# A change to a kernel

A Trainium2 kernel in Tile for eight cores. Each change is traced through the code before it is run; then its result is given, and at the end why.

## The reference

~~~python
import numpy as np
import jax
import jax.numpy as jnp
def _softmax(x, axis=-1):
    return jax.nn.softmax(x, axis=axis)
def _gelu(x):
    return jax.nn.gelu(x, approximate=True)
def _silu(x):
    return jax.nn.silu(x)
def _sigmoid(x):
    return jax.nn.sigmoid(x)
def _layernorm(x, axis=-1, eps=1e-05):
    m = jnp.mean(x, axis=axis, keepdims=True)
    v = jnp.var(x, axis=axis, keepdims=True)
    return (x - m) / jnp.sqrt(v + eps)
def _scatter_add(tgt, idx, src, axis=0):
    return tgt.at[idx].add(src)
def _segment_sum(src, seg, n):
    return jax.ops.segment_sum(src, seg, n)
kernel_name = 'mk_conv_preact_d1_conv_nhwc512_r2_c3d0ce'
def setup_float32(seed: int=0):
    np.random.seed(seed)
    _w = jnp.asarray
    def _rec_inputs():
        import jax
        import jax.numpy as jnp
        _gk = jax.random.key(0)
        x = -0.0003957 + 1 * jax.random.normal(jax.random.fold_in(_gk, 1), (8, 56, 56, 256), jnp.float32)
        return x
    x = _rec_inputs()
    def _L0_conv_setup():
        import jax, jax.numpy as jnp
        import numpy as np
        DIM = 256
        HEADS = 8
        HEAD_DIM = DIM // HEADS
        N_WIN = 7
        TOPK = 4
        SCALE = DIM ** (-0.5)
        def _grid2seq(t, rs):
            B, C, H, W = t.shape
            rh, rw = (H // rs[0], W // rs[1])
            t = t.reshape(B, HEADS, HEAD_DIM, rh, rs[0], rw, rs[1])
            t = t.transpose(0, 1, 3, 5, 4, 6, 2)
            return (t.reshape(B, HEADS, rh * rw, rs[0] * rs[1], HEAD_DIM), rh, rw)
        def _seq2grid(t, rh, rw, rs):
            B, m, nreg, _, d = t.shape
            t = t.reshape(B, m, rh, rw, rs[0], rs[1], d)
            t = t.transpose(0, 1, 6, 2, 4, 3, 5)
            return t.reshape(B, m * d, rh * rs[0], rw * rs[1])
        key = jax.random.key(0)
        ks = jax.random.split(key, 7)
        B, H, W = (8, 56, 56)
        x = jax.random.normal(ks[0], (B, H, W, DIM), dtype=jnp.float32)
        qkv_w = jax.random.normal(ks[1], (3 * DIM, DIM), dtype=jnp.float32) * DIM ** (-0.5)
        qkv_b = jnp.zeros((3 * DIM,), dtype=jnp.float32)
        lepe_w = jax.random.normal(ks[2], (DIM, 1, 3, 3), dtype=jnp.float32) * 0.1
        lepe_b = jnp.zeros((DIM,), dtype=jnp.float32)
        out_w = jax.random.normal(ks[3], (DIM, DIM), dtype=jnp.float32) * DIM ** (-0.5)
        out_b = jnp.zeros((DIM,), dtype=jnp.float32)
        return {'x': x, 'qkv_w': qkv_w, 'qkv_b': qkv_b, 'lepe_w': lepe_w, 'lepe_b': lepe_b, 'out_w': out_w, 'out_b': out_b}
    _L0_conv_all = _L0_conv_setup()
    _L0_conv_in = {k: v for k, v in _L0_conv_all.items() if k in ('qkv_w', 'qkv_b', 'lepe_w', 'lepe_b', 'out_w', 'out_b')}
    del _L0_conv_all
    return {'x': x, 'L0_conv_qkv_w': _L0_conv_in['qkv_w'], 'L0_conv_qkv_b': _L0_conv_in['qkv_b'], 'L0_conv_lepe_w': _L0_conv_in['lepe_w'], 'L0_conv_lepe_b': _L0_conv_in['lepe_b'], 'L0_conv_out_w': _L0_conv_in['out_w'], 'L0_conv_out_b': _L0_conv_in['out_b']}
def reference_float32(x, L0_conv_qkv_w, L0_conv_qkv_b, L0_conv_lepe_w, L0_conv_lepe_b, L0_conv_out_w, L0_conv_out_b):
    import jax
    import jax.numpy as jnp
    def _L0_conv_ref(x, qkv_w, qkv_b, lepe_w, lepe_b, out_w, out_b):
        import jax, jax.numpy as jnp
        import numpy as np
        DIM = 256
        HEADS = 8
        HEAD_DIM = DIM // HEADS
        N_WIN = 7
        TOPK = 4
        SCALE = DIM ** (-0.5)
        def _grid2seq(t, rs):
            B, C, H, W = t.shape
            rh, rw = (H // rs[0], W // rs[1])
            t = t.reshape(B, HEADS, HEAD_DIM, rh, rs[0], rw, rs[1])
            t = t.transpose(0, 1, 3, 5, 4, 6, 2)
            return (t.reshape(B, HEADS, rh * rw, rs[0] * rs[1], HEAD_DIM), rh, rw)
        def _seq2grid(t, rh, rw, rs):
            B, m, nreg, _, d = t.shape
            t = t.reshape(B, m, rh, rw, rs[0], rs[1], d)
            t = t.transpose(0, 1, 6, 2, 4, 3, 5)
            return t.reshape(B, m * d, rh * rs[0], rw * rs[1])
        xc = x.transpose(0, 3, 1, 2)
        N, C, H, W = xc.shape
        rs = (H // N_WIN, W // N_WIN)
        qkv = jnp.einsum('nchw,oc->nohw', xc, qkv_w) + qkv_b[None, :, None, None]
        q, k, v = jnp.split(qkv, 3, axis=1)
        def pool(t):
            t = t.reshape(N, C, N_WIN, rs[0], N_WIN, rs[1])
            return t.mean(axis=(3, 5))
        q_r = jax.lax.stop_gradient(pool(q)).transpose(0, 2, 3, 1).reshape(N, N_WIN * N_WIN, C)
        k_r = jax.lax.stop_gradient(pool(k)).reshape(N, C, N_WIN * N_WIN)
        a_r = q_r @ k_r
        _, idx_r = jax.lax.top_k(a_r, TOPK)
        idx_r = jnp.broadcast_to(idx_r[:, None], (N, HEADS, N_WIN * N_WIN, TOPK))
        qs, rh, rw = _grid2seq(q, rs)
        ks_, _, _ = _grid2seq(k, rs)
        vs, _, _ = _grid2seq(v, rs)
        bsz, nh, kv_nreg, kv_rsz, hd = ks_.shape
        q_nreg = qs.shape[2]
        idx = idx_r[:, :, :, :, None, None]
        key_g = jnp.take_along_axis(ks_[:, :, None], idx, axis=3)
        val_g = jnp.take_along_axis(vs[:, :, None], idx, axis=3)
        key_g = key_g.reshape(bsz, nh, q_nreg, TOPK * kv_rsz, hd)
        val_g = val_g.reshape(bsz, nh, q_nreg, TOPK * kv_rsz, hd)
        attn = jnp.einsum('bhnqd,bhnkd->bhnqk', qs * SCALE, key_g)
        attn = jax.nn.softmax(attn, axis=-1)
        out = jnp.einsum('bhnqk,bhnkd->bhnqd', attn, val_g)
        out = _seq2grid(out, rh, rw, rs)
        lepe = jax.lax.conv_general_dilated(v, lepe_w, window_strides=(1, 1), padding='SAME', feature_group_count=DIM, dimension_numbers=('NCHW', 'OIHW', 'NCHW'))
        lepe = lepe + lepe_b[None, :, None, None]
        out = out + lepe
        out = jnp.einsum('nchw,oc->nohw', out, out_w) + out_b[None, :, None, None]
        return out.transpose(0, 2, 3, 1)
    def _gn(v, G=32, eps=1e-05):
        B_, H_, W_, C_ = v.shape
        g = v.reshape(B_, H_, W_, G, C_ // G)
        m = jnp.mean(g, axis=(1, 2, 4), keepdims=True)
        s = jnp.var(g, axis=(1, 2, 4), keepdims=True)
        return ((g - m) / jnp.sqrt(s + eps)).reshape(v.shape)
    def _ln_c(v, eps=1e-06):
        m = jnp.mean(v, axis=-1, keepdims=True)
        s = jnp.var(v, axis=-1, keepdims=True)
        return (v - m) / jnp.sqrt(s + eps)
    def _ln_t(v, eps=1e-05):
        m = jnp.mean(v, axis=-1, keepdims=True)
        s = jnp.var(v, axis=-1, keepdims=True)
        return (v - m) / jnp.sqrt(s + eps)
    def _to_tokens(v):
        B_, H_, W_, C_ = v.shape
        return v.reshape(B_, H_ * W_, C_)
    def _from_tokens(t, like):
        return t.reshape(like.shape)
    x = x + _L0_conv_ref(_gn(x), L0_conv_qkv_w, L0_conv_qkv_b, L0_conv_lepe_w, L0_conv_lepe_b, L0_conv_out_w, L0_conv_out_b)
    return x
_drawn_inputs = setup_float32
def setup_float32(seed=0):
    import zlib
    import numpy as np
    out = dict(_drawn_inputs(seed))
    spreads = {'L0_conv_qkv_b': (0.0, 0.1), 'L0_conv_lepe_b': (0.0, 0.1), 'L0_conv_out_b': (0.0, 0.1)}
    factors = {}
    for name, (base, spread) in spreads.items():
        noise = np.random.default_rng([zlib.crc32(name.encode()), seed]).standard_normal(out[name].shape)
        drawn = base * np.exp(spread * noise) if base else spread * noise
        out[name] = jnp.asarray(drawn.astype(out[name].dtype))
    for name, factor in factors.items():
        out[name] = (out[name] * factor).astype(out[name].dtype)
    return out
def setup_inputs():
    return {k: jnp.asarray(v).astype(jnp.bfloat16) for k, v in setup_float32(0).items()}
def reference(**inputs):
    out = reference_float32(**{k: v.astype(jnp.float32) for k, v in inputs.items()})
    return jax.tree.map(lambda v: v.astype(jnp.bfloat16), out)
~~~

## The kernel

This version passes the check below. Parts that the changes do not touch are left out, as marked.

~~~python
from contextlib import ExitStack
import numpy as np
import ml_dtypes
import concourse.bass as bass
from concourse import mybir
from concourse.libnrt import PhysicalAddress, logical_to_physical_core_id, get_dma_mask_from_physical
bf = mybir.dt.bfloat16
f32 = mybir.dt.float32
i32 = mybir.dt.int32
u32 = mybir.dt.uint32
ET = mybir.EngineType
AF = mybir.ActivationFunctionType
ALU = mybir.AluOpType
AX = mybir.AxisListType
REC = 386
def input_shard_spec():
    return {"x": (("core_a", "core_b", "hbm"), None, None, None)}
def kernel(tc, ins, outs):
    nc = tc.nc
    PE, V, A, G, SP = nc.tensor, nc.vector, nc.scalar, nc.gpsimd, nc.sync
    x = ins["x"]
    qkv_w, qkv_b = ins["L0_conv_qkv_w"], ins["L0_conv_qkv_b"]
    lepe_w, lepe_b = ins["L0_conv_lepe_w"], ins["L0_conv_lepe_b"]
    out_w, out_b = ins["L0_conv_out_w"], ins["L0_conv_out_b"]
    out = outs[0]
    outf = out[:, :, :, :].rearrange("b h w c -> b (h w) c")
    cb = np.zeros((128, 128 + 8 + 128 + 32), np.float32)
    for c in range(96):
        cb[c, 264 + c % 32] = 1.0
    cb[:, :128] = np.eye(128)
    for p in range(112):
        cb[p, 128 + (p % 14) // 2] = 1.0 / 64
    cb[:, 136:264] = 1.0
    cf = np.zeros((128, 258), np.float32)
    for p in range(128):
        cf[p, (p // 8) * 8:(p // 8) * 8 + 8] = 1.0 / 392
    cf[:, 128:256] = np.eye(128)
    for p in range(128):
        cf[p, 256 + (p // 32) % 2] = 1.0
    cb_d = nc.inline_tensor(cb.astype(ml_dtypes.bfloat16), name="cb_const")
    cf_d = nc.inline_tensor(cf, name="cf_const")
    with tc.sbuf_pool(name="sb", bufs=1) as p, tc.tile_pool(name="dr", bufs=1, space=bass.MemoryType.DRAM) as dp, ExitStack() as es:
        pro = es.enter_context(ExitStack())
        pp0 = pro.enter_context(tc.psum_pool(name="ps0", bufs=1))
        banks = [pp0.tile([128, 512], f32, name=f"B{i}")[:] for i in range(8)]
        S, O, M = [], [], []
        VD = dp.tile([2, 128, 3364], bf, name="VD")
        cbt = p.tile([128, 296], bf, name="cbt")
        cft = p.tile([128, 258], f32, name="cft")
        x_sb = [p.tile([112, 4, 256], bf, name=f"x{s}") for s in range(7)]
        w_sb = p.tile([128, 6, 256], bf, name="w_sb")
        NXL = 5
        XL = [p.tile([128, 2, 4, 580], bf, name=f"XL{i}") for i in range(NXL)]
        XA = XL[0][:].rearrange("p e g x -> p (e g x)")
        WT = XA[:, 0:1536].rearrange("p (h c) -> p h c", h=2)
        wo_sb = XA[:, 1536:2048].rearrange("p (k c) -> p k c", k=2)
        brow = XA[0:1, 2048:3328]
        iexp = XA[0:49, 3328:3524].rearrange("p (r k) -> p r k", k=4)
        lwx = p.tile([96, 8, 3], bf, name="lwx")
        NDR = 4
        R = [dp.tile([8, 448, 256], bf, name=f"R{s}") if s < NDR else p.tile([112, 7, 1024], bf, name=f"R{s}") for s in range(7)]
        R2 = [dp.tile([8, 448, 256], bf, name=f"R2{s}") for s in range(7)]
        bad_me = p.tile([16, 16], f32, name="bad_me")
        bad_all = p.tile([16, 8, 16], f32, name="bad_all")
        xf = x[:, :, :, :].rearrange("b h w c -> (b h w) c")
        A.dma_start(out=cbt[:], in_=cb_d[:, :])
        A.dma_start(out=brow[0:1, 1024:1280], in_=out_b[:].unsqueeze(0))
        for s in range(7):
            SP.dma_start(out=x_sb[s][:], in_=xf[448 * s:448 * s + 448, :].rearrange("(p t) c -> p t c", t=4))
        SP.dma_start(out=w_sb[:], in_=qkv_w[:, :].rearrange("(k p) c -> p k c", p=128))
        SP.dma_start(out=cft[:], in_=cf_d[:, :])
        SP.dma_start(out=wo_sb, in_=out_w[:, :].rearrange("(k p) c -> p k c", p=128))
        SP.dma_start(out=brow[0:1, 0:256], in_=qkv_b[0:256].unsqueeze(0))
        for e in range(2):
            SP.dma_start(out=brow[0:1, 512 + 128 * e:640 + 128 * e].rearrange("o (k d) -> o k d", d=32),
                         in_=qkv_b[512:768].unsqueeze(0).rearrange("o (k e d) -> o e k d", k=4, e=2)[:, e])
            SP.dma_start(out=brow[0:1, 768 + 128 * e:896 + 128 * e].rearrange("o (k d) -> o k d", d=32),
                         in_=lepe_b[:].unsqueeze(0).rearrange("o (k e d) -> o e k d", k=4, e=2)[:, e])
        lwn = p.tile([32, 8, 9], bf, name="lwn")
        SP.dma_start(out=lwn[:], in_=lepe_w[:, :, :, :].rearrange("(k c) o a b -> c k (o a b)", c=32))
        I = cbt[:, 0:128]
        ones = cbt[:, 136:264]
        A.preload_act_table_set("natural_log_exp_and_others")
        with tc.collective(replica_groups=[list(range(8))], shared_outs=[r[:] for r in R + R2] + [bad_all[:]], sems=9) as cc, tc.manual_schedule():
            mm = PE.matmul
            xT = [p.tile([128, 2, 448], bf, name=f"xT{s}") for s in range(7)]
            KV = p.tile([128, 49, REC], bf, name="KV")
            VTs = [p.tile([128, 2, 8, 58], bf, name=f"VTs{i}") for i in range(2)]
            VTs += [XL[4][:].rearrange("p e g x -> p (e g x)")[:, 928 * i:928 * i + 928].rearrange("p (e r w) -> p e r w", e=2, r=8)
                    for i in range(5)]
            for i in range(7):
# ... lines 92 to 96 left out
            WoT = p.tile([128, 2, 256], bf, name="WoT")
            WTs = p.tile([128, 2, 768], bf, name="WTs")
            ob_b = p.tile([128, 256], bf, name="ob_b")
            wz = p.tile([128, 512], bf, name="wz")
            V.memset(wz[:], 0.0)
            def warm(n, b):
                for _ in range(n):
                    mm((banks[b] if isinstance(b, int) else b)[:, 0:512], wz[:, 0:128], wz[:], start=True, stop=True)
            def wt_part(h):
                bk = [banks[5], banks[2]] if h == 0 else [banks[3], banks[0]]
                for k in range(6):
                    b = bk[0][:, k * 128:k * 128 + 128] if k < 4 else bk[1][:, (k - 4) * 128:(k - 4) * 128 + 128]
                    mm(b, w_sb[:, k, h * 128:h * 128 + 128], I, start=True, stop=True)
                A.copy(WT[:, h, 0:512], bk[0][:, 0:512])
                A.copy(WT[:, h, 512:768].rearrange("p (e k d) -> p e k d", e=2, k=4),
                       bk[1][:, 0:256].rearrange("p (k e d) -> p e k d", k=4, e=2))
            epst = p.tile([128, 1], f32, name="epst")
            G.memset(epst[:], 1e-5)
            dgl = p.tile([96, 24, 32], bf, name="dgl")
            wop = w_sb[:, 0:2, :].rearrange("p a c -> p (a c)").rearrange("p (k e c) -> p k e c", k=2, e=2)
            def add_bias(s):
                G.tensor_tensor(x_sb[s][:], x_sb[s][:], ob_b[0:112, :].unsqueeze(1).to_broadcast([112, 4, 256]), ALU.add)
            warm(8, 4)
            NST, NPT = 6, 4
            stg = [p.tile([128, 4, REC], bf, name=f"stg{i}") for i in range(NST)]
            XS = stg[5][:].rearrange("p k c -> p (k c)")
# ... lines 123 to 125 left out
            sums = p.tile([128, 7], f32, name="sums")
            PT = [p.tile([128, 1024], bf, name=f"PT{i}") for i in range(NPT)]
            junk = PT[0][:, 0:448]
            st = p.tile([128, 4], f32, name="st")
            pbank = banks[7]
            for s in range(7):
                for h in range(2):
                    tb = banks[(2 * s + h) % 4]
                    tv = tb[:, 0:448].rearrange("p (r i k t) -> p t i r k", r=7, i=8, k=2, t=4)
                    for t in range(4):
                        lh = x_sb[s][:, t, h * 128:h * 128 + 128]
                        mm(tv[:, t], lh, I[0:112, 0:112], start=True, stop=True)
                        mm(pbank[:, h * 49 + s * 7:h * 49 + s * 7 + 7], lh, cbt[0:112, 128:135],
                           start=(t == 0), stop=(t == 3))
                        if h == 1:
                            mm(banks[4][:, 0:128], lh, lh, start=(s == 0 and t == 0), stop=(s == 6 and t == 3))
                    A.copy(xT[s][:, h, :], tb[:, 0:448])
                    if h == 0 and s < 6:
                        V.scalar_tensor_tensor(junk, xT[s][:, h, :], 1.0, xT[s][:, h, :], ALU.mult, ALU.mult,
                                               accum_out=sums[:, s:s + 1])
                if s == 0:
                    mm(banks[5][:, 0:256], ones[0:1, :], brow[0:1, 1024:1280], start=True, stop=True)
                    A.copy(ob_b[:], banks[5][:, 0:256])
                add_bias(s)
            for h in range(2):
                wt_part(h)
            for k in range(2):
                for e in range(2):
# ... lines 154 to 171 left out
            mean = p.tile([128, 2], f32, name="mean")
            var = p.tile([128, 2], f32, name="var")
            rstd = p.tile([128, 2], f32, name="rstd")
# ... lines 175 to 184 left out
            bcol = p.tile([128, 6], f32, name="bcol")
# ... lines 186 to 192 left out
            mhl = p.tile([128, 2, 2], bf, name="mhl")
# ... lines 194 to 196 left out
            load = {"A": 0.0, "V": 1500.0}
            def on_act(cols):
                ca, cv = (61 + cols) / 1.2, (65 + cols) / 0.96
                if load["A"] + ca <= load["V"] + cv:
                    load["A"] += ca
                    return True
                load["V"] += cv
                return False
            nb, nbank = [0], [5]
            def bank():
                b = banks[nb[0] % nbank[0]]
                nb[0] += 1
                return b
            def kproj(s):
                for f in range(2):
                    b = bank()
                    for h in range(2):
                        mm(b[:, 0:448], WTs[:, h, 256 + f * 128:384 + f * 128], xT[s][:, h, :], start=(h == 0), stop=(h == 1))
                    for e in range(2):
                        o = KV[:, s * 7:s * 7 + 7, f * 128 + e * 64:f * 128 + e * 64 + 64]
                        i = b[:, 0:448].rearrange("p (r q) -> p r q", q=64)
                        if on_act(448):
                            A.activation(o, i, AF.Copy, scale=cft[:, 256 + e:257 + e])
                        else:
                            V.tensor_scalar(o, i, cft[:, 256 + e:257 + e], None, ALU.mult)
            def vproj(r0):
                n = min(4, 49 - r0)
                b = bank()
# ... lines 225 to 259 left out
            ar = p.tile([49, 49], f32, name="ar")
            mx = p.tile([49, 8], f32, name="mx")
            mi = p.tile([49, 8], u32, name="mi")
            mib = p.tile([49, 4], bf, name="mib")
            ix = p.tile([1, 196], i32, name="ix")
# ... lines 265 to 275 left out
            beff = p.tile([128, 4], f32, name="beff")
            bL = p.tile([128, 2], f32, name="bL")
            bt = p.tile([128, 4], f32, name="bt")
# ... lines 279 to 281 left out
            Q = [p.tile([128, 2, 448], bf, name=f"Q{i}") for i in range(2)]
            On = [p.tile([128, 4, 2, 128], bf, name=f"On{i}") for i in range(2)]
            OL = [p.tile([128, 2, 448], bf, name=f"OL{i}") for i in range(2)]
            rc = p.tile([128, 49, 4], f32, name="rc")
# ... lines 286 to 290 left out
            okc = p.tile([128, 1], f32, name="okc")
            okb = p.tile([128, 1], bf, name="okb")
            bad = p.tile([1, 1], i32, name="bad")
            badf = p.tile([1, 1], f32, name="badf")
            rmax = p.tile([128, 2], f32, name="rmax")
            def gather(n, to=None, share=True):
                s, j = divmod(n, 7)
                to = stg[n % NST] if to is None else to
# ... lines 299 to 310 left out
                        V.tensor_copy(to[:, k, :].bitcast(f32), KV32[:, bass.ds(regs["V"][4 * n + k], REC // 2)])
                for k in range(nv, 4):
                    v = regs[s][j * 4 + k]
                    G.tensor_copy(to[:, k, :].bitcast(f32), KV32[:, bass.ds(v, REC // 2)])
            def scores(n):
                s, j = divmod(n, 7)
                t, st_ = S[n % 2], stg[n % NST]
                for k in range(4):
                    for f in range(2):
                        for b in range(2):
                            mm(t[:, b, f * 256 + k * 64:f * 256 + k * 64 + 64],
                               st_[64 * b:64 * b + 64, k, f * 128:f * 128 + 128],
                               Q[s % 2][64 * b:64 * b + 64, f, j * 64:j * 64 + 64], start=True, stop=True,
                               tile_position=(64 * b, 0))
            def expo(n):
                A.activation(PT[n % NPT][:].rearrange("p (k b q) -> p b k q", b=2, q=64),
                             S[n % 2][:].rearrange("p b (k q) -> p b k q", q=64), AF.Exp, scale=0.0625)
            def av(n, pt=None, sg=None):
                pt, sg = PT[n % NPT] if pt is None else pt, stg[n % NST] if sg is None else sg
                c = n % 2 * 132
                for f in range(2):
                    for k in range(4):
                        for e in range(2):
                            mm(O[0][:, e, c + f * 65:c + f * 65 + 65],
                               pt[64 * e:64 * e + 64, (f * 4 + k) * 128:(f * 4 + k) * 128 + 128],
                               sg[64 * e:64 * e + 64, k, 256 + f * 64:321 + f * 64],
                               start=(k == 0), stop=(k == 3), tile_position=(64 * e, 0))
            def norm(n, m):
                c = n % 2
                V.reciprocal(rc[:, n:n + m, :].rearrange("p r (e f) -> p r e f", e=2),
                             O[0][:, :, 0:264].rearrange("p e (r x) -> p r e x", r=2)[:, c:c + m, :, 64:66])
                for n in range(n, n + m):
                    s, j = divmod(n, 7)
                    q, rp = divmod(j, 2)
                    Ov = O[0][:, :, n % 2 * 132:n % 2 * 132 + 132].rearrange("p e (f x) -> p e f x", f=2)
                    r_ = rc[:, n, :].rearrange("p (e f) -> p e f", e=2)
                    for b in range(2):
                        P_ = slice(64 * b, 64 * b + 64)
                        V.tensor_tensor(On[s % 2][64 * rp:64 * rp + 64, q].rearrange("p e (f b d) -> p e f b d", f=2, b=2)[:, :, :, b],
                                        Ov[P_, :, :, 32 * b:32 * b + 32], r_[P_].unsqueeze(3).to_broadcast([64, 2, 2, 32]), ALU.mult)
# ... lines 351 to 354 left out
            spare = []
            def mbank():
                if spare:
                    return spare.pop(0)
                if not M:
                    return bank()
                mi_[0] += 1
                return M[mi_[0] % 2]
            def qproj(s, f, fin=None):
                b = mbank()
                for h in range(2):
                    mm(b[:, 0:448], WTs[:, h, f * 128:f * 128 + 128], xT[s][:, h, :], start=(h == 0), stop=(h == 1))
                if s > 1 and f == 0 or s < 1 and on_act(448):
                    A.activation(Q[s % 2][:, f, :], b[:, 0:448], AF.Identity, bias=beff[:, f:f + 1])
                else:
                    V.tensor_scalar(Q[s % 2][:, f, :], b[:, 0:448], beff[:, f:f + 1], None, ALU.add)
            def vt(s, es=(0, 1)):
                bs = {e: mbank() for e in es}
                for j in range(7):
# ... lines 374 to 391 left out
            Lb = {}
            def shift(s):
                for dx in range(3):
                    SP.dma_start(out=XL[s % NXL][32 * dx:32 * dx + 32, :, :, 0:578].rearrange("p e g x -> p (e g) x"),
                                 in_=VD[:, :, 464 * s + dx:464 * s + dx + 578].rearrange("e (g c) x -> c (e g) x", c=32))
            def lepe(s, e):
                Lb[s, e] = mbank()
                for a in range(3):
                    for g in range(4):
                        mm(Lb[s, e][32 * g:32 * g + 32, 0:448].rearrange("p (i w) -> p i w", i=8),
                           dgl[:, (2 * g + e) * 3 + a, :],
                           XL[s % NXL][0:96, e, g, :].rearrange("p (r w) -> p r w", w=58)[:, a:a + 8, 0:56],
                           start=(a == 0), stop=(a == 2), tile_position=(0, 32 * g))
            def ot(s, e):
                L = Lb[s, e]
                for q in range(4):
                    if q < 3:
                        o = L[:, 0:448].rearrange("p (i r j) -> p r i j", i=8, r=7)[:, 2 * q:2 * q + 2]
                        mm(o, On[s % 2][:, q, e, :], I, start=False, stop=True, skip_group_check=True)
                    else:
                        o = L[:, 0:448].rearrange("p (i r j) -> p r i j", i=8, r=7)[:, 6]
                        mm(o, On[s % 2][:, q, e, :], I[:, 0:64], start=False, stop=True, skip_group_check=True)
                if s == 6 and e == 0:
                    A.activation(OL[s % 2][:, e, :], L[:, 0:448], AF.Identity, bias=bL[:, e:e + 1])
                else:
                    V.tensor_scalar(OL[s % 2][:, e, :], L[:, 0:448], bL[:, e:e + 1], None, ALU.add)
            Pb = {}
            def proj(s, t):
                if t % 2 == 0:
                    Pb[s] = mbank()
                b = Pb[s]
                for e in range(2):
                    mm(b[0:112, (t % 2) * 256:(t % 2) * 256 + 256],
                       OL[s % 2][:, e, :].rearrange("p (w t) -> p t w", t=4)[:, t], WoT[:, e, :], start=(e == 0),
                       stop=(e == 1 and not (s == 6 and t > 1)))
                if s == 6 and t > 1:
                    mm(b[0:112, (t % 2) * 256:(t % 2) * 256 + 256], I[0:112, 0:112], x_sb[s][:, t, :], start=False, stop=True)
                if s == 6 and t == 3:
                    A.copy(x_sb[s][:, 2:4, :], b[0:112, 0:512].rearrange("p (t c) -> p t c", t=2))
                elif t % 2 == 1:
                    V.tensor_tensor(x_sb[s][:, t - 1:t + 1, :], b[0:112, 0:512].rearrange("p (t c) -> p t c", t=2),
                                    x_sb[s][:, t - 1:t + 1, :], ALU.add)
            def send(s, R, sem):
                for arm in tc.SwitchCoreId([ET.Pool], n=128):
                    rank = arm.logical % 8
                    dst = logical_to_physical_core_id(arm.logical - rank, arm.node_id_4, trn_type="TRN2")
                    mask = get_dma_mask_from_physical(arm.pa.phys, dst)
                    pa = PhysicalAddress.from_phys(dst, node_id=arm.node_id_4)
                    if rank != 0:
                        cc.remote_dma(R[s][rank].rearrange("(p t) c -> p t c", t=4) if sem == 8 or s < NDR else
                                      R[s][:, rank - 1].rearrange("p (t c) -> p t c", t=4), x_sb[s][:], remote_sem=cc.sems[sem],
                                      pid=pa.pnc, routing_id=pa.rid, dma_engine_mask=mask)
                    elif sem == 0:
                        cc.wait_entry_barrier(synchronizes=[r[:] for r in R])
            def store(s, R, sem):
                for arm in tc.SwitchCoreId([ET.SP, ET.Pool], n=128):
                    if arm.logical % 8:
                        continue
                    dst = logical_to_physical_core_id(arm.logical, arm.node_id_4, trn_type="TRN2")
                    n = 0
                    for r in range(1, 8):
                        ph = logical_to_physical_core_id(arm.logical + r, arm.node_id_4, trn_type="TRN2")
                        n += bin(get_dma_mask_from_physical(ph, dst)).count("1")
                    own(s)
                    if sem == 8 and s < 6:
                        continue
                    if sem == 8:
                        n *= 7
                    for z in range(7) if sem == 8 else [s]:
                        if z == (0 if sem == 8 else s):
                            cc.wait_inc(cc.sems[sem], n, acquire=[r[:] for r in R] if sem == 8 else [R[s][:]])
                        for r in range(1, 8):
                            if sem == 8 or s < NDR:
                                SP.dma_start(out=outf[r, 448 * z:448 * z + 448, :], in_=R[z][r])
                            else:
                                SP.dma_start(out=outf[r, 448 * z:448 * z + 448, :].rearrange("(p t) c -> p (t c)", t=4),
                                             in_=R[z][:, r - 1])
            def all_ordinary():
                z = rc[:].rearrange("p n k -> p (n k)")
                V.tensor_scalar(okj, z, 1e-30, 1e30, ALU.max, ALU.min)
                V.scalar_tensor_tensor(okj, okj, 1.0, z, ALU.mult, ALU.not_equal, accum_out=okc[:])
                V.tensor_copy(okb[:], okc[:])
                b = mbank()
                mm(b[:, 0:1], ones, okb[:], start=True, stop=True)
                V.tensor_scalar(bad_me[:], b[0:16, 0:1].to_broadcast([16, 16]), 0.5, None, ALU.is_gt)
                n = cc.remote_dma_broadcast_einops(bad_all[:], bad_me[:], remote_sem=cc.sems[7], repeat="R p f -> S p R f")
                cc.wait_inc(cc.sems[7], n, acquire=[bad_all[:]])
                V.reduce_sum(badf[:], bad_all[0:1].rearrange("p r f -> p (r f)"), axis=AX.X)
                V.tensor_copy(bad[:], badf[:])
            def again():
                sg, pq, pt = stg[0], PT[0], PT[1]
                for s in range(7):
                    SP.dma_start(out=x_sb[s][:], in_=xf[448 * s:448 * s + 448, :].rearrange("(p t) c -> p t c", t=4))
                    add_bias(s)
                    shift(s)
                    for f in range(2):
                        qproj(s, f)
                    for m in range(7 * s, 7 * s + 7):
                        j = m % 7
                        gather(m, sg, False)
                        for f in range(2):
                            b = mbank()
                            for k in range(4):
                                for h in range(2):
                                    mm(b[64 * h:64 * h + 64, k * 128:k * 128 + 128], Q[s % 2][64 * h:64 * h + 64, f, j * 64:j * 64 + 64],
                                       sg[64 * h:64 * h + 64, k, f * 128:f * 128 + 128], start=True, stop=True,
                                       tile_position=(64 * h, 64 * h))
                            bv = b[:, 0:512].rearrange("p (k e q) -> p e k q", e=2, q=64)
                            V.tensor_reduce(rmax[:], bv, op=ALU.max, axis=AX.XY)
                            V.tensor_scalar(rmax[:], rmax[:], -0.0625, None, ALU.mult)
                            for e in range(2):
                                A.activation(pq[:, f * 512:f * 512 + 512].rearrange("p (k e q) -> p e k q", e=2, q=64)[:, e], bv[:, e],
                                             AF.Exp, scale=0.0625, bias=rmax[:, e:e + 1])
                            b = mbank()
                            for k in range(4):
                                mm(b[:, k * 128:k * 128 + 128], pq[:, f * 512 + k * 128:f * 512 + k * 128 + 128], I, start=True, stop=True)
                            V.tensor_copy(pt[:, f * 512:f * 512 + 512], b[:, 0:512])
                        av(m, pt, sg)
                        norm(m, 1)
                    for e in range(2):
                        lepe(s, e)
                        ot(s, e)
                    for t in range(4):
                        proj(s, t)
                    send(s, R2, 8)
                    store(s, R2, 8)
            def own(s):
                SP.dma_start(out=outf[0, 448 * s:448 * s + 448, :].rearrange("(p t) c -> p t c", t=4), in_=x_sb[s][:])
            END = [(7 * s + 6) // 2 for s in range(7)]
            work = [[] for _ in range(26)]
            add = lambda P, f, *a: work[P].append((f, a))
# ... lines 523 to 528 left out
            for s in range(6):
                P = END[s]
# ... lines 531 to 547 left out
                if s == 1:
                    add(P - 1, store, 0, R, 0)
                for t in range(4):
                    add(P, proj, s, t)
                add(P, send, s, R, s)
                if s > 0:
                    add(P, store, s, R, s)
            add(23, lepe, 6, 0)
            add(23, lepe, 6, 1)
            add(25, ot, 6, 0)
            add(25, ot, 6, 1)
            for t in range(4):
                add(25, proj, 6, t)
            add(25, send, 6, R, 6)
            add(25, store, 6, R, 6)
            for s in range(3, 7):
                kproj(s)
                if s == 5:
# ... lines 566 to 590 left out
            S.extend(pp.tile([128, 2, 512], f32, name=f"S{i}") for i in range(2))
            O.append(pp.tile([128, 2, 512], f32, name="O"))
            M.extend(pp.tile([128, 512], f32, name=f"M{i}") for i in range(2))
# ... lines 594 to 615 left out
                    f(*a)
            for f, a in work[25]:
                f(*a)
                if f is ot and a[1]:
                    warm(2, S[1][:, 0])
            all_ordinary()
            flag = nc.values_load(bad[0:1, 0:1], min_val=0, max_val=128,
                                  skip_runtime_bounds_check_because="a sum of 128 comparisons")
            with tc.If(flag != 0, preferred_fallthrough_block=False):
                again()
~~~

## The check

Each version is built for the chip and then run in the instruction-level simulator with its race detector on. The run must end, and the outputs must be finite and agree with the reference within bounds. A version can fail by a data race, a semaphore race, a deadlock, NaN or inf, wrong values, a read of memory that it has not written, or a refusal by the build. The simulator fills memory that was never written with NaN and refuses most reads of bytes that still belong to an earlier tile. Tile gives a tile its slot at its first write; tiles of one tag take their slots in the order in which the code first writes them, while other ready work may be reordered; a deadlock over slots is found when the kernel is built. The race detector takes semaphore waits and drains, with what follows from them, as order. Queue order serves between TensorE's matmuls and transposes, except in the row-tile case below; on another engine it does not order a compute instruction's write after an earlier compute instruction's read, whatever the distance. It also counts as data races, when nothing orders them, two engines on one PSUM bank and 32-partition quadrant, reads included; two matmuls from different row tiles of one tiling mode into one bank and quadrant; and two Pool instructions in which different Q7 cores both read or both write the same 16 partitions, the cores being counted from each operand's start partition. A wait on an engine's compute instruction covers its earlier compute instructions. Most reads of SBUF or PSUM bytes last written under another tensor's name are refused, padding included.

## Change 1, to the kernel above

~~~diff
--- before.py
+++ after.py
@@ -24,13 +24,17 @@
     out_w, out_b = ins["L0_conv_out_w"], ins["L0_conv_out_b"]
     out = outs[0]
     outf = out[:, :, :, :].rearrange("b h w c -> b (h w) c")
-    cb = np.zeros((128, 128 + 8 + 128 + 32), np.float32)
+    cb = np.zeros((128, 128 + 8 + 128 + 32 + 14), np.float32)
     for c in range(96):
         cb[c, 264 + c % 32] = 1.0
     cb[:, :128] = np.eye(128)
     for p in range(112):
         cb[p, 128 + (p % 14) // 2] = 1.0 / 64
     cb[:, 136:264] = 1.0
+    for p in range(128):
+        cb[p, 296 + (p % 16) // 4] = 1.0 / 64
+        if p < 96:
+            cb[p, 307 + (p % 12) // 4] = 1.0 / 64
     cf = np.zeros((128, 258), np.float32)
     for p in range(128):
         cf[p, (p // 8) * 8:(p // 8) * 8 + 8] = 1.0 / 392
@@ -45,9 +49,18 @@
         banks = [pp0.tile([128, 512], f32, name=f"B{i}")[:] for i in range(8)]
         S, O, M = [], [], []
         VD = dp.tile([2, 128, 3364], bf, name="VD")
-        cbt = p.tile([128, 296], bf, name="cbt")
+        cbt = p.tile([128, 310], bf, name="cbt")
         cft = p.tile([128, 258], f32, name="cft")
-        x_sb = [p.tile([112, 4, 256], bf, name=f"x{s}") for s in range(7)]
+        PIECE = [(112, 4)] * 6 + [(128, 2), (96, 2)]
+        x_sb = [p.tile([n, t, 256], bf, name=f"x{s}") for s, (n, t) in enumerate(PIECE)]
+        def px(ap, s):
+            ap = ap[448 * min(s, 6):448 * min(s, 6) + 448, :]
+            if s < 6:
+                return ap.rearrange("(p t) c -> p (t c)", t=4)
+            return ap.rearrange("(i w t) c -> i w (t c)", i=8, t=2)[:, 0:16] if s == 6 else \
+                ap.rearrange("(i w t) c -> i w (t c)", i=8, t=2)[:, 16:28]
+        def sx(ap, s):
+            return ap
         w_sb = p.tile([128, 6, 256], bf, name="w_sb")
         NXL = 5
         XL = [p.tile([128, 2, 4, 580], bf, name=f"XL{i}") for i in range(NXL)]
@@ -58,15 +71,18 @@
         iexp = XA[0:49, 3328:3524].rearrange("p (r k) -> p r k", k=4)
         lwx = p.tile([96, 8, 3], bf, name="lwx")
         NDR = 4
-        R = [dp.tile([8, 448, 256], bf, name=f"R{s}") if s < NDR else p.tile([112, 7, 1024], bf, name=f"R{s}") for s in range(7)]
-        R2 = [dp.tile([8, 448, 256], bf, name=f"R2{s}") for s in range(7)]
+        R = [dp.tile([8, 448, 256], bf, name=f"R{s}") if s < NDR else p.tile([n, 7, 256 * t], bf, name=f"R{s}")
+             for s, (n, t) in enumerate(PIECE)]
+        R2 = [dp.tile([8, n * t, 256], bf, name=f"R2{s}") for s, (n, t) in enumerate(PIECE)]
         bad_me = p.tile([16, 16], f32, name="bad_me")
         bad_all = p.tile([16, 8, 16], f32, name="bad_all")
         xf = x[:, :, :, :].rearrange("b h w c -> (b h w) c")
         A.dma_start(out=cbt[:], in_=cb_d[:, :])
         A.dma_start(out=brow[0:1, 1024:1280], in_=out_b[:].unsqueeze(0))
-        for s in range(7):
-            SP.dma_start(out=x_sb[s][:], in_=xf[448 * s:448 * s + 448, :].rearrange("(p t) c -> p t c", t=4))
+        def load_x(s):
+            SP.dma_start(out=sx(x_sb[s][:].rearrange("p t c -> p (t c)"), s), in_=px(xf, s))
+        for s in range(8):
+            load_x(s)
         SP.dma_start(out=w_sb[:], in_=qkv_w[:, :].rearrange("(k p) c -> p k c", p=128))
         SP.dma_start(out=cft[:], in_=cf_d[:, :])
         SP.dma_start(out=wo_sb, in_=out_w[:, :].rearrange("(k p) c -> p k c", p=128))
@@ -81,7 +97,7 @@
         I = cbt[:, 0:128]
         ones = cbt[:, 136:264]
         A.preload_act_table_set("natural_log_exp_and_others")
-        with tc.collective(replica_groups=[list(range(8))], shared_outs=[r[:] for r in R + R2] + [bad_all[:]], sems=9) as cc, tc.manual_schedule():
+        with tc.collective(replica_groups=[list(range(8))], shared_outs=[r[:] for r in R + R2] + [bad_all[:]], sems=10) as cc, tc.manual_schedule():
             mm = PE.matmul
             xT = [p.tile([128, 2, 448], bf, name=f"xT{s}") for s in range(7)]
             KV = p.tile([128, 49, REC], bf, name="KV")
@@ -115,7 +131,8 @@
             dgl = p.tile([96, 24, 32], bf, name="dgl")
             wop = w_sb[:, 0:2, :].rearrange("p a c -> p (a c)").rearrange("p (k e c) -> p k e c", k=2, e=2)
             def add_bias(s):
-                G.tensor_tensor(x_sb[s][:], x_sb[s][:], ob_b[0:112, :].unsqueeze(1).to_broadcast([112, 4, 256]), ALU.add)
+                n, t = PIECE[s]
+                G.tensor_tensor(x_sb[s][:], x_sb[s][:], ob_b[0:n, :].unsqueeze(1).to_broadcast([n, t, 256]), ALU.add)
             warm(8, 4)
             NST, NPT = 6, 4
             stg = [p.tile([128, 4, REC], bf, name=f"stg{i}") for i in range(NST)]
@@ -131,14 +148,19 @@
             for s in range(7):
                 for h in range(2):
                     tb = banks[(2 * s + h) % 4]
-                    tv = tb[:, 0:448].rearrange("p (r i k t) -> p t i r k", r=7, i=8, k=2, t=4)
-                    for t in range(4):
-                        lh = x_sb[s][:, t, h * 128:h * 128 + 128]
-                        mm(tv[:, t], lh, I[0:112, 0:112], start=True, stop=True)
-                        mm(pbank[:, h * 49 + s * 7:h * 49 + s * 7 + 7], lh, cbt[0:112, 128:135],
-                           start=(t == 0), stop=(t == 3))
+                    if s < 6:
+                        tv = tb[:, 0:448].rearrange("p (r i k t) -> p t i r k", r=7, i=8, k=2, t=4)
+                        parts = [(s, t, tv[:, t], 128) for t in range(4)]
+                    else:
+                        parts = [(6, t, tb[:, 0:256].rearrange("p (r i k t) -> p t i r k", r=4, i=8, k=4, t=2)[:, t], 296) for t in range(2)]
+                        parts += [(7, t, tb[:, 256:448].rearrange("p (r i k t) -> p t i r k", r=3, i=8, k=4, t=2)[:, t], 303) for t in range(2)]
+                    for z, (pc, t, o, m) in enumerate(parts):
+                        n = PIECE[pc][0]
+                        lh = x_sb[pc][:, t, h * 128:h * 128 + 128]
+                        mm(o, lh, I[0:n, 0:n], start=True, stop=True)
+                        mm(pbank[:, h * 49 + s * 7:h * 49 + s * 7 + 7], lh, cbt[0:n, m:m + 7], start=(z == 0), stop=(z == 3))
                         if h == 1:
-                            mm(banks[4][:, 0:128], lh, lh, start=(s == 0 and t == 0), stop=(s == 6 and t == 3))
+                            mm(banks[4][:, 0:128], lh, lh, start=(s == 0 and z == 0), stop=(s == 6 and z == 3))
                     A.copy(xT[s][:, h, :], tb[:, 0:448])
                     if h == 0 and s < 6:
                         V.scalar_tensor_tensor(junk, xT[s][:, h, :], 1.0, xT[s][:, h, :], ALU.mult, ALU.mult,
@@ -147,6 +169,7 @@
                     mm(banks[5][:, 0:256], ones[0:1, :], brow[0:1, 1024:1280], start=True, stop=True)
                     A.copy(ob_b[:], banks[5][:, 0:256])
                 add_bias(s)
+            add_bias(7)
             for h in range(2):
                 wt_part(h)
             for k in range(2):
@@ -411,10 +434,7 @@
                     else:
                         o = L[:, 0:448].rearrange("p (i r j) -> p r i j", i=8, r=7)[:, 6]
                         mm(o, On[s % 2][:, q, e, :], I[:, 0:64], start=False, stop=True, skip_group_check=True)
-                if s == 6 and e == 0:
-                    A.activation(OL[s % 2][:, e, :], L[:, 0:448], AF.Identity, bias=bL[:, e:e + 1])
-                else:
-                    V.tensor_scalar(OL[s % 2][:, e, :], L[:, 0:448], bL[:, e:e + 1], None, ALU.add)
+                V.tensor_scalar(OL[s % 2][:, e, :], L[:, 0:448], bL[:, e:e + 1], None, ALU.add)
             Pb = {}
             def proj(s, t):
                 if t % 2 == 0:
@@ -423,14 +443,49 @@
                 for e in range(2):
                     mm(b[0:112, (t % 2) * 256:(t % 2) * 256 + 256],
                        OL[s % 2][:, e, :].rearrange("p (w t) -> p t w", t=4)[:, t], WoT[:, e, :], start=(e == 0),
-                       stop=(e == 1 and not (s == 6 and t > 1)))
-                if s == 6 and t > 1:
-                    mm(b[0:112, (t % 2) * 256:(t % 2) * 256 + 256], I[0:112, 0:112], x_sb[s][:, t, :], start=False, stop=True)
-                if s == 6 and t == 3:
-                    A.copy(x_sb[s][:, 2:4, :], b[0:112, 0:512].rearrange("p (t c) -> p t c", t=2))
-                elif t % 2 == 1:
+                       stop=(e == 1))
+                if t % 2 == 1:
                     V.tensor_tensor(x_sb[s][:, t - 1:t + 1, :], b[0:112, 0:512].rearrange("p (t c) -> p t c", t=2),
                                     x_sb[s][:, t - 1:t + 1, :], ALU.add)
+            def lepe_p(s):
+                w0, w = (0, 32) if s == 6 else (32, 24)
+                Lb[s] = mbank()
+                for e in range(2):
+                    for a in range(3):
+                        for g in range(4):
+                            mm(Lb[s][32 * g:32 * g + 32, e * 8 * w:e * 8 * w + 8 * w].rearrange("p (i w) -> p i w", i=8),
+                               dgl[:, (2 * g + e) * 3 + a, :],
+                               XL[6 % NXL][0:96, e, g, :].rearrange("p (r w) -> p r w", w=58)[:, a:a + 8, w0:w0 + w],
+                               start=(a == 0), stop=(a == 2), tile_position=(0, 32 * g))
+            def ot_p(s):
+                w0, r = (0, 4) if s == 6 else (256, 3)
+                for e in range(2):
+                    L = Lb[s][:, e * 64 * r:e * 64 * r + 64 * r]
+                    o = L.rearrange("p (i r j) -> p r i j", i=8, r=r)
+                    for q in range(2):
+                        full = s == 6 or q == 0
+                        mm(o[:, 2 * q:2 * q + 2] if full else o[:, 2], On[0][:, q + 2 * (s - 6), e, :], I if full else I[:, 0:64],
+                           start=False, stop=True, skip_group_check=True)
+                for e in range(2):
+                    L = Lb[s][:, e * 64 * r:e * 64 * r + 64 * r]
+                    if e == 0 and s == 7:
+                        A.activation(OL[0][:, e, w0:w0 + 64 * r], L, AF.Identity, bias=bL[:, e:e + 1])
+                    else:
+                        V.tensor_scalar(OL[0][:, e, w0:w0 + 64 * r], L, bL[:, e:e + 1], None, ALU.add)
+            def proj_p(s):
+                w0, n = (0, 128) if s == 6 else (256, 96)
+                b = mbank()
+                for t in range(2):
+                    for e in range(2):
+                        mm(b[0:n, t * 256:t * 256 + 256], OL[0][:, e, w0:w0 + 2 * n].rearrange("p (w t) -> p t w", t=2)[:, t], WoT[:, e, :],
+                           start=(e == 0), stop=(e == 1 and not (s == 7 and t == 1)))
+                    if s == 7 and t == 1:
+                        mm(b[0:n, 256:512], I[0:n, 0:n], x_sb[s][:, 1, :], start=False, stop=True)
+                m = 512 if s == 6 else 256
+                V.tensor_tensor(x_sb[s][:].rearrange("p t c -> p (t c)")[:, 0:m], b[0:n, 0:m],
+                                x_sb[s][:].rearrange("p t c -> p (t c)")[:, 0:m], ALU.add)
+                if s == 7:
+                    A.copy(x_sb[s][:, 1, :], b[0:n, 256:512])
             def send(s, R, sem):
                 for arm in tc.SwitchCoreId([ET.Pool], n=128):
                     rank = arm.logical % 8
@@ -438,8 +493,9 @@
                     mask = get_dma_mask_from_physical(arm.pa.phys, dst)
                     pa = PhysicalAddress.from_phys(dst, node_id=arm.node_id_4)
                     if rank != 0:
-                        cc.remote_dma(R[s][rank].rearrange("(p t) c -> p t c", t=4) if sem == 8 or s < NDR else
-                                      R[s][:, rank - 1].rearrange("p (t c) -> p t c", t=4), x_sb[s][:], remote_sem=cc.sems[sem],
+                        t = PIECE[s][1]
+                        cc.remote_dma(R[s][rank].rearrange("(p t) c -> p t c", t=t) if sem == 9 or s < NDR else
+                                      R[s][:, rank - 1].rearrange("p (t c) -> p t c", t=t), x_sb[s][:], remote_sem=cc.sems[sem],
                                       pid=pa.pnc, routing_id=pa.rid, dma_engine_mask=mask)
                     elif sem == 0:
                         cc.wait_entry_barrier(synchronizes=[r[:] for r in R])
@@ -453,19 +509,17 @@
                         ph = logical_to_physical_core_id(arm.logical + r, arm.node_id_4, trn_type="TRN2")
                         n += bin(get_dma_mask_from_physical(ph, dst)).count("1")
                     own(s)
-                    if sem == 8 and s < 6:
+                    if sem == 9 and s < 7:
                         continue
-                    if sem == 8:
-                        n *= 7
-                    for z in range(7) if sem == 8 else [s]:
-                        if z == (0 if sem == 8 else s):
-                            cc.wait_inc(cc.sems[sem], n, acquire=[r[:] for r in R] if sem == 8 else [R[s][:]])
+                    cc.wait_inc(cc.sems[sem], n * (8 if sem == 9 else 1), acquire=[r[:] for r in R] if sem == 9 else [R[s][:]])
+                    for z in range(8) if sem == 9 else [s]:
                         for r in range(1, 8):
-                            if sem == 8 or s < NDR:
-                                SP.dma_start(out=outf[r, 448 * z:448 * z + 448, :], in_=R[z][r])
+                            if sem == 9 or s < NDR:
+                                i_ = R[z][r].rearrange("(p t) c -> p (t c)", t=4) if z < 6 else \
+                                    R[z][r].rearrange("(i w t) c -> i w (t c)", i=8, t=2)
                             else:
-                                SP.dma_start(out=outf[r, 448 * z:448 * z + 448, :].rearrange("(p t) c -> p (t c)", t=4),
-                                             in_=R[z][:, r - 1])
+                                i_ = sx(R[z][:, r - 1], z)
+                            SP.dma_start(out=px(outf[r], z), in_=i_)
             def all_ordinary():
                 z = rc[:].rearrange("p n k -> p (n k)")
                 V.tensor_scalar(okj, z, 1e-30, 1e30, ALU.max, ALU.min)
@@ -474,15 +528,16 @@
                 b = mbank()
                 mm(b[:, 0:1], ones, okb[:], start=True, stop=True)
                 V.tensor_scalar(bad_me[:], b[0:16, 0:1].to_broadcast([16, 16]), 0.5, None, ALU.is_gt)
-                n = cc.remote_dma_broadcast_einops(bad_all[:], bad_me[:], remote_sem=cc.sems[7], repeat="R p f -> S p R f")
-                cc.wait_inc(cc.sems[7], n, acquire=[bad_all[:]])
+                n = cc.remote_dma_broadcast_einops(bad_all[:], bad_me[:], remote_sem=cc.sems[8], repeat="R p f -> S p R f")
+                cc.wait_inc(cc.sems[8], n, acquire=[bad_all[:]])
                 V.reduce_sum(badf[:], bad_all[0:1].rearrange("p r f -> p (r f)"), axis=AX.X)
                 V.tensor_copy(bad[:], badf[:])
             def again():
                 sg, pq, pt = stg[0], PT[0], PT[1]
                 for s in range(7):
-                    SP.dma_start(out=x_sb[s][:], in_=xf[448 * s:448 * s + 448, :].rearrange("(p t) c -> p t c", t=4))
-                    add_bias(s)
+                    for z in [s] if s < 6 else [6, 7]:
+                        load_x(z)
+                        add_bias(z)
                     shift(s)
                     for f in range(2):
                         qproj(s, f)
@@ -508,15 +563,20 @@
                             V.tensor_copy(pt[:, f * 512:f * 512 + 512], b[:, 0:512])
                         av(m, pt, sg)
                         norm(m, 1)
-                    for e in range(2):
+                    for e in range(2) if s < 6 else []:
                         lepe(s, e)
                         ot(s, e)
-                    for t in range(4):
+                    for t in range(4) if s < 6 else []:
                         proj(s, t)
-                    send(s, R2, 8)
-                    store(s, R2, 8)
+                    for z in [s] if s < 6 else [6, 7]:
+                        if s == 6:
+                            lepe_p(z)
+                            ot_p(z)
+                            proj_p(z)
+                        send(z, R2, 9)
+                        store(z, R2, 9)
             def own(s):
-                SP.dma_start(out=outf[0, 448 * s:448 * s + 448, :].rearrange("(p t) c -> p t c", t=4), in_=x_sb[s][:])
+                SP.dma_start(out=px(outf[0], s), in_=sx(x_sb[s][:].rearrange("p t c -> p (t c)"), s))
             END = [(7 * s + 6) // 2 for s in range(7)]
             work = [[] for _ in range(26)]
             add = lambda P, f, *a: work[P].append((f, a))
@@ -552,14 +612,16 @@
                 add(P, send, s, R, s)
                 if s > 0:
                     add(P, store, s, R, s)
-            add(23, lepe, 6, 0)
-            add(23, lepe, 6, 1)
-            add(25, ot, 6, 0)
-            add(25, ot, 6, 1)
-            for t in range(4):
-                add(25, proj, 6, t)
-            add(25, send, 6, R, 6)
-            add(25, store, 6, R, 6)
+            add(23, lepe_p, 6)
+            add(23, ot_p, 6)
+            add(24, lepe_p, 7)
+            add(24, proj_p, 6)
+            add(24, send, 6, R, 6)
+            add(24, store, 6, R, 6)
+            add(25, ot_p, 7)
+            add(25, proj_p, 7)
+            add(25, send, 7, R, 7)
+            add(25, store, 7, R, 7)
             for s in range(3, 7):
                 kproj(s)
                 if s == 5:
@@ -616,7 +678,7 @@
                     f(*a)
             for f, a in work[25]:
                 f(*a)
-                if f is ot and a[1]:
+                if f is ot_p:
                     warm(2, S[1][:, 0])
             all_ordinary()
             flag = nc.values_load(bad[0:1, 0:1], min_val=0, max_val=128,
~~~

### Trace

1. Hunks in order.
- `cb`/`cbt` grow from 296 to 310 columns, with pooling columns 296..299 and 307..309.
- `PIECE`, `px`, `sx`: slab 6 becomes pieces 6 (128x2) and 7 (96x2); `x_sb`, `R`, `R2` get 8 entries; `load_x` replaces the load.
- `sems` goes from 9 to 10.
- `add_bias` takes the piece shape; a call for piece 7 is added.
- The transpose, pooling and Gram loop uses `parts`.
- `ot` and `proj` lose their s == 6 branches; `lepe_p`, `ot_p`, `proj_p` are new, with one bank per piece in `Lb[s]`.
- `send`/`store`: sem 9 for R2, sem 8 for the flag, wait n*8.
- `again` and `own` follow the pieces.
- Work lists 23, 24, 25 and the `warm` test change.

2. Pooling constants. Piece 6 holds p = i*16 + w with w in 0..15, a pixel pair. Four pairs make a region, so (p % 16)//4 is 0..3. The slice 296:303 has regions 0..3 set and 300..302 zero. Piece 7 has p = i*12 + w, and the slice 303:310 puts 307..309 at offsets 4..6. The 310 columns suffice, and 1/64 is exact in bf16.

3. Transposes for s = 6. Piece 6 writes `tb[:, 0:256]` viewed [8, 4, 4] = 128 columns for each t, address r*64 + i*8 + k*2 + t. Column p = i*16 + r*4 + k, so the order i, r, k agrees. Piece 7 writes 256:448 as [8, 3, 4] = 96. The `pbank` group has z = 0..3 with start at 0, and the next group begins after its stop. The Gram group in `banks[4]` has one start, at s = 0, z = 0. Closed by the index arithmetic.

4. Space. The two split `x_sb` tiles are 1024 B each against one of 2048 B. `R[6]` and `R[7]` are 7*512*2 = 7168 B each against 14336 B. Only `cbt` grows, by 28 B before padding. No concern.

5. Do the DMA operands agree? For s < 6 both sides are [112, 1024]. For piece 6, `px` gives [8, 16, 512] and `sx` returns [128, 512] unchanged: 65536 elements each, in the same flat order. Piece 7 gives [8, 12, 512] against [96, 512]. The SBUF side keeps its partitions in dim 0, which the Trainium skill's DMA page demands; by that page, splitting it into (i w) would have mis-addressed. Whether the builder accepts equal counts with unequal ranks is not stated, so it stays a residual build risk. R2 for z >= 6 is viewed [8, 16, 512] or [8, 12, 512], like `px`.

6. Semaphores. Pieces 0..7 use sems 0..7, the flag uses 8, and R2 uses 9: ten in all. Each of seven ranks sends 8 pieces on sem 9, and `store` skips the wait until s = 7, then waits n*8. Piece 7 in the normal path waits n on sem 7 once. No count is shared, and the entry barrier still goes with sem 0. This closes.

7. Schedule of the tail. `ot_p(6)` at 23 reads `On[0][:, 0:2]`, regions 42..45, pairs 21 and 22. `ot_p(7)` at 25 reads q = 2, 3, regions 46..48. The loop that runs the lists is left out. Since END ties slab s's `proj` to the pair of its last region, pair 22 before list 23 fits. The last q uses `I[:, 0:64]`, as `ot` did; who fills its upper 64 partitions of `On` is left out.

8. `lepe_p(6)` against the written-bits. It takes one bank, `Lb[s] = mbank()`, with w = 32. The loops are `for e`, `for a`, `for g`, with `start=(a == 0)`.
- e = 0, a = 0, g = 0: writes partitions 0:32, columns 0:256, start set. Bits for the whole bank on quadrant 0 are cleared, then set for 0:256.
- e = 0, a = 1, 2: accumulate into 0:256. At a = 2 the data there is the full convolution.
- e = 1, a = 0, g = 0: writes partitions 0:32, columns 256:512, start set.

What does that last start clear? The Trainium skill's PSUM page says that on trn2 a `first_mm` matmul clears the bits, though not the data, over the whole 2 KiB bank on the quadrants it writes. So the bits of columns 0:256 on quadrant 0 go to clear, while 256:512 are set. g = 1, 2, 3 do the same to quadrants 1, 2, 3. a = 1, 2 of e = 1 touch only 256:512.

9. Next on that bank comes `ot_p(6)`. e = 0, q = 0 writes `o[:, 0:2]` inside columns 0:256, all 128 partitions, with `start=False`. Is the convolution still added to? Its bits are clear, so the matmul overwrites. q = 1 writes regions 2 and 3, disjoint columns, and overwrites them too. e = 1 lies in 256:512 with bits set and accumulates correctly.

For e = 0, `OL[0][:, 0, 0:256]` therefore holds attention plus `bL`, without the local convolution. Could something set the bits again in between? Between the e = 1 start and `ot_p`, the only writes shown to this bank are those of e = 1, in other columns. `skip_group_check=True` silences the simulator's group check on these matmuls.

10. Piece 7: w = 24, e = 0 at 0:192, e = 1 at 192:384, the same bank. The same clear happens, and its e = 0 half is lost too. The earlier `lepe` avoided this because `Lb[s, e] = mbank()` gave each e its own bank, so each quadrant saw one start.

11. Size of the error. The convolution has nine taps of spread 0.1 on v of spread about 1, near 0.3 per channel. Attention averages 256 keys with weak scores, so it is much smaller. Half the channels of slab 6 lose their main term before the output projection, moving 448 of 3136 pixels of every image by about 0.2 per element, beside outputs near 1. The numbers stay finite. This is far beyond bf16 rounding.

12. `proj_p`. For t = 1 the start clears the bits of t = 0's columns, but t = 0's group is complete and gets no more matmuls. For s = 7, t = 1, the x matmul follows e = 1 on set bits. Vector reads columns 0:256 and Scalar 256:512 of that bank; both touch one bank, and Tile serializes same-bank accesses of two engines. The rhs partition order i*16 + pair matches `OL`'s (i r j) columns. Correct.

13. Row tiles. `lepe_p` keeps K = 96 at row 0 with column tiles 32*g, and `ot_p` uses K = 128 from row 0, so no second row tile meets the bank. `f is ot_p` in list 25 still triggers `warm` on `S[1]`, outside `Lb`.

14. Weighing. The written-bit clear in `lepe_p` followed by `start=False` in `ot_p` is certain on every schedule, since both run on TensorE in program order, and it raises no error. The rank mismatch of the piece 6 and 7 DMAs is only a possible build refusal. Semaphores, constants and shapes close. The forecast is a run that ends with finite but wrong output in the last eight image rows.

Verdict before the run: it gives wrong values (chance of passing: 5 in 100).

### Result

The version gave wrong values.

~~~text
AssertionError: relative error 7.471531e-02 > 2e-2
assert 0.07471530517579207 < 0.02
~~~

## Trying a fix

Steps 8 to 10 of the trace already found this fault: in `lepe_p` the e = 1 `start` clears the e = 0 bits for pieces 6 and 7. The relative error of 7.471531e-02 against the bound 2e-2 fits step 11's estimate over one seventh of the pixels. Separate banks keep every start apart.

~~~diff
--- before.py
+++ after.py
@@ -450,9 +450,9 @@
             def lepe_p(s):
                 w0, w = (0, 32) if s == 6 else (32, 24)
-                Lb[s] = mbank()
                 for e in range(2):
+                    Lb[s, e] = mbank()
                     for a in range(3):
                         for g in range(4):
-                            mm(Lb[s][32 * g:32 * g + 32, e * 8 * w:e * 8 * w + 8 * w].rearrange("p (i w) -> p i w", i=8),
+                            mm(Lb[s, e][32 * g:32 * g + 32, 0:8 * w].rearrange("p (i w) -> p i w", i=8),
                                dgl[:, (2 * g + e) * 3 + a, :],
                                XL[6 % NXL][0:96, e, g, :].rearrange("p (r w) -> p r w", w=58)[:, a:a + 8, w0:w0 + w],
@@ -461,5 +461,5 @@
                 w0, r = (0, 4) if s == 6 else (256, 3)
                 for e in range(2):
-                    L = Lb[s][:, e * 64 * r:e * 64 * r + 64 * r]
+                    L = Lb[s, e][:, 0:64 * r]
                     o = L.rearrange("p (i r j) -> p r i j", i=8, r=r)
                     for q in range(2):
@@ -468,5 +468,5 @@
                            start=False, stop=True, skip_group_check=True)
                 for e in range(2):
-                    L = Lb[s][:, e * 64 * r:e * 64 * r + 64 * r]
+                    L = Lb[s, e][:, 0:64 * r]
                     if e == 0 and s == 7:
                         A.activation(OL[0][:, e, w0:w0 + 64 * r], L, AF.Identity, bias=bL[:, e:e + 1])
@@ -615,6 +615,6 @@
             add(23, lepe_p, 6)
             add(23, ot_p, 6)
+            add(24, proj_p, 6)
             add(24, lepe_p, 7)
-            add(24, proj_p, 6)
             add(24, send, 6, R, 6)
             add(24, store, 6, R, 6)
~~~

Each `(s, e)` now has one start per quadrant, so `ot_p` adds onto set bits. The risk is bank rotation: `M` has two banks, and piece 7 holds two from list 24 to 25. `proj_p` of piece 6 therefore takes its bank first. The earlier kernel held two banks over the same lists, so a clash with left-out calls of `mbank` is unlikely. No tile is added, and the error's size leaves little room for a second fault. Chance of passing: 90 in 100.

The patched version passed the check.

The run confirms that separate banks for the two halves restore the values. This cures the fault in the normal path. `again` calls the same functions, but nothing shown tells that the run took that branch. The swap in list 24 was not tested alone, and the patched version was not run on a chip. It gives up one bank per piece and piece 7's convolution ahead of `proj_p` of piece 6. That no left-out `mbank` call would clash was a guess, and so was the count of two banks, since `mbank` takes from `spare` first and the lines that fill `spare` are not printed.

## Why change 1 failed

The deciding rule comes from the Trainium skill's PSUM page: a `first_mm` matmul clears the written-bits, not the data, over the whole 2 KiB bank on the quadrants it writes, and a later matmul without it overwrites there. `Lb[s, e] = mbank()` in `lepe` protected these lines before the change. By the skill page trn2 behaves the same and raises no error, so a chip would also return wrong numbers (not run).

The trace in hindsight. The forecast was right, and steps 8 and 9 decided it by following the bits from the e = 1 start to `ot_p`. Step 12 is loose in two places. Its "Vector reads columns 0:256 and Scalar 256:512" holds only for piece 7; for piece 6, `m = 512 if s == 6 else 256` gives Vector all 512 columns and Scalar none. Its "rhs partition order i*16 + pair" is piece 6's order, while `x_sb` is a matmul's rhs in `proj_p` only for piece 7, where the order is i*12 + pair; the `OL` columns are the stationary operand and match in both pieces, so its conclusion stands. The patched version passed with the same DMAs, so the rank doubt of steps 5 and 14 is settled for the build. Step 11's sizes were estimates; the message gives only the overall error. Step 7 rested partly on left-out lines, as did step 13's "outside `Lb`", since what `spare` holds is not printed. Step 12 left its claim about Tile's ordering unproved under `tc.manual_schedule()`, though the pass of the patched version, with `proj_p` unchanged, shows no objection there.

To carry over. When two accumulation groups are merged into one PSUM bank and later matmuls add with `start=False`, check every start on each bank and quadrant: a later group's start makes the next add to the earlier group's columns an overwrite.
